# A change to a kernel

A Trainium2 kernel in raw Bass. Each change is traced through the code before it is run; then its result is given, and at the end why.

## The inputs

From the reference program:

~~~python
kernel_name = 'mk_dlrm_tower_d1_rec_r8_4d5736'
~~~

The reference program's inputs, by name, type and shape:

~~~text
dense_ctx: float32 [512, 16]
ids: int32 [512, 32]
tbl_0: float32 [1250, 256]
tbl_1: float32 [1000, 256]
tbl_2: float32 [1000, 256]
tbl_3: float32 [1250, 256]
tbl_4: float32 [1250, 256]
tbl_5: float32 [1000, 256]
tbl_6: float32 [1000, 256]
tbl_7: float32 [12500, 256]
tbl_8: float32 [1000, 256]
tbl_9: float32 [1000, 256]
tbl_10: float32 [1250, 256]
tbl_11: float32 [12500, 256]
tbl_12: float32 [1000, 256]
tbl_13: float32 [1000, 256]
tbl_14: float32 [1250, 256]
tbl_15: float32 [1000, 256]
tbl_16: float32 [1250, 256]
tbl_17: float32 [1250, 256]
tbl_18: float32 [12500, 256]
tbl_19: float32 [1000, 256]
tbl_20: float32 [1000, 256]
tbl_21: float32 [1250, 256]
tbl_22: float32 [1250, 256]
tbl_23: float32 [1000, 256]
tbl_24: float32 [1000, 256]
tbl_25: float32 [1000, 256]
tbl_26: float32 [12500, 256]
tbl_27: float32 [1000, 256]
tbl_28: float32 [12500, 256]
tbl_29: float32 [1250, 256]
tbl_30: float32 [12500, 256]
tbl_31: float32 [1250, 256]
W_top1: float32 [512, 512]
b_top1: float32 [512]
W_top2: float32 [512, 256]
b_top2: float32 [256]
W_top3: float32 [256, 1]
~~~

## The kernel

This version passes the check below.

~~~python
from contextlib import ExitStack
import concourse.bass as bass
from concourse import mybir
P = 128
F = 32
D = 256
B = 512
DENSE = 16
H1, H2 = 512, 256
KD = D // P
FH = 4
HOT_ROWS = 1000
HP, HC = 125, 8
HH = HC // 2
UNIT = 32
FS = P // UNIT
SLOTS = F // FS
PAIRS = SLOTS // 2
TILE = 128
TILES = B // TILE
UNITS = TILE // UNIT
HOT_B = B - TILE
EX = P // F
GROUPS = UNIT // EX
QJ = F // EX
N1, N2 = H1 // P, H2 // P
HI, LO = 0, 1
def dlrm_program(nc, tables, row_ids, row_base, hot_ids, hot_row_number, dense_t, identity,
                 w1, w1_dense, b1, w2, b2, w3, y):
    f32, f32r, i32 = mybir.dt.float32, mybir.dt.float32r, mybir.dt.int32
    ACT = mybir.ActivationFunctionType
    ALU = mybir.AluOpType
    with ExitStack() as ctx:
        def sb(name, shape, dt=f32):
            return ctx.enter_context(nc.sbuf_tensor(name, shape, dt))
        def ps(name, shape):
            return ctx.enter_context(nc.psum_tensor(name, shape, f32))
        def sem(name):
            return ctx.enter_context(nc.semaphore(name))
        ids_sb = sb("ids_sb", [P, TILES * UNITS * SLOTS], i32)
        base_sb = sb("base_sb", [P, TILES * UNITS * SLOTS], i32)
        row_idx = sb("row_idx", [P, TILES * UNITS * SLOTS], i32)
        tile_idx = sb("tile_idx", [P, UNITS * SLOTS], i32)
        hot_ids_sb = sb("hot_ids_sb", [HP, FH, HOT_B], i32)
        hot_row_sb = sb("hot_row_sb", [HP, HC])
        one_hot = sb("one_hot", [HP, 2, HC, HOT_B], f32r)
        hot_table = sb("hot_table", [HP, 2, 2, HC, D], f32r)
        hot_t = sb("hot_t", [P, KD, HOT_B, FH])
        ident = sb("ident", [P, P])
        emb = sb("emb", [P, UNITS * SLOTS, D])
        emb_t = sb("emb_t", [P, 2, 2, KD, UNIT, F], f32r)
        feat = sb("feat", [P, QJ, B])
        dense_sb = sb("dense_sb", [DENSE, B])
        w1_sb = sb("w1_sb", [P, QJ, H1])
        w1_dense_sb = sb("w1_dense_sb", [DENSE, H1])
        w2_sb = sb("w2_sb", [P, N1, H2])
        w3_sb = sb("w3_sb", [P, N2])
        b1_sb = sb("b1_sb", [P, N1])
        b2_sb = sb("b2_sb", [P, N2])
        h1 = sb("h1", [P, N1, TILE])
        h2 = sb("h2", [P, N2, TILE])
        y_sb = sb("y_sb", [1, B])
        def staged(f, half):
            words = HH * D
            place = w1_sb[0:HP, :, :].rearrange("p a b -> p (a b)")
            return place[:, (f % 2 * 2 + half) * words:(f % 2 * 2 + half + 1) * words]
        def hot_part(f, half, part):
            return hot_table[:, f % 2, part, half * HH:(half + 1) * HH, :].rearrange("p k d -> p (k d)")
        tr_ps = [ps(f"tr_ps{i}", [P, KD, UNIT, 2 * FS]) for i in range(2)]
        dots_ps = ps("dots_ps", [P, GROUPS, 2, P])
        top_ps = [ps(f"top_ps{i}", [P, 4, TILE]) for i in range(2)]
        def hot_ps(c):
            return top_ps[c][:, 0:HOT_B // TILE, :].rearrange("p a b -> p (a b)")
        ids_loaded = sem("ids_loaded")
        hot_row_loaded = sem("hot_row_loaded")
        hot_ids_loaded = [sem(f"hot_ids_loaded{f}") for f in range(FH)]
        table_loaded = [[sem(f"table_loaded{f}_{half}") for half in range(2)] for f in range(FH)]
        ident_loaded = sem("ident_loaded")
        biases_loaded = sem("biases_loaded")
        weights_loaded = sem("weights_loaded")
        idx_based = sem("idx_based")
        idx_ready = sem("idx_ready")
        units_begun = sem("units_begun")
        gathered = [[sem(f"gathered{u}_{p}") for p in range(PAIRS)] for u in range(UNITS)]
        one_hot_ready = sem("one_hot_ready")
        hi_split = sem("hi_split")
        lo_split = sem("lo_split")
        hot_done = sem("hot_done")
        hot_copied = sem("hot_copied")
        transposed = sem("transposed")
        pair_hi = sem("pair_hi")
        pair_lo = sem("pair_lo")
        hot_hi = sem("hot_hi")
        hot_lo = sem("hot_lo")
        dots_done = sem("dots_done")
        hi_lo_out = sem("hi_lo_out")
        extracted = sem("extracted")
        l1_done = sem("l1_done")
        h1_ready = sem("h1_ready")
        l2_done = sem("l2_done")
        h2_ready = sem("h2_ready")
        l3_done = sem("l3_done")
        y_ready = sem("y_ready")
        y_stored = sem("y_stored")
        WEIGHT_LOADS = 4 + QJ
        block = ctx.enter_context(nc.Block())
        @block.sync
        def _(sp):
            sp.dma_start(ids_sb[:], row_ids).then_inc(ids_loaded, 16)
            sp.dma_start(base_sb[:], row_base).then_inc(ids_loaded, 16)
            sp.dma_start(hot_row_sb[:], hot_row_number).then_inc(hot_row_loaded, 16)
            for f in range(FH):
                if f < 2:
                    sp.dma_start(hot_ids_sb[:, f, :], hot_ids[f].partition_broadcast(HP)).then_inc(hot_ids_loaded[f], 16)
            for f in range(FH):
                if f >= 2:
                    sp.dma_start(hot_ids_sb[:, f, :], hot_ids[f].partition_broadcast(HP)).then_inc(hot_ids_loaded[f], 16)
                    sp.wait_ge(lo_split, 2 * (f - 1))
                first_row = tables.shape[0] - (FH - f) * HOT_ROWS
                table = tables[first_row:first_row + HOT_ROWS, :].rearrange("(p h k) d -> h p (k d)", h=2, k=HH)
                for half in range(2):
                    if f > 0:
                        sp.wait_ge(transposed, (f - 1) * PAIRS + half + 2)
                    sp.dma_start(staged(f, half), table[half]).then_inc(table_loaded[f][half], 16)
                if f == 0:
                    sp.dma_start(ident[:], identity).then_inc(ident_loaded, 16)
            sp.dma_start(dense_sb[:], dense_t).then_inc(weights_loaded, 16)
            sp.dma_start(w1_dense_sb[:], w1_dense).then_inc(weights_loaded, 16)
            sp.dma_start(w2_sb[:], w2).then_inc(weights_loaded, 16)
            sp.dma_start(w3_sb[:], w3).then_inc(weights_loaded, 16)
            sp.dma_start(b1_sb[:], b1).then_inc(biases_loaded, 16)
            sp.dma_start(b2_sb[:], b2).then_inc(biases_loaded, 16)
            sp.wait_ge(lo_split, 2 * FH)
            for j in range(QJ):
                sp.wait_ge(transposed, (UNITS - 1) * PAIRS + 1 + j // 2)
                sp.dma_start(w1_sb[:, j, :], w1[:, j, :]).then_inc(weights_loaded, 16)
            sp.wait_ge(y_ready, TILES)
            sp.dma_start(y, y_sb[:]).then_inc(y_stored, 16)
            sp.wait_ge(y_stored, 16)
        @block.gpsimd
        def _(pool):
            def gather_tile(t, t_first):
                for u in range(UNITS):
                    pool.wait_ge(idx_ready, t * UNITS + u + 1)
                    if not t_first:
                        pool.wait_ge(transposed, ((t - 1) * UNITS + u + 1) * PAIRS)
                    pool.sem_inc(units_begun, 1)
                    for s in range(SLOTS if t_first else SLOTS - 1):
                        slot = u * SLOTS + s
                        nc.gpsimd.indirect_dma_start(
                            emb[:, slot, :], None, tables,
                            bass.IndirectOffsetOnAxis(tile_idx[:, slot:slot + 1], 0),
                        ).then_inc(gathered[u][s // 2], 16)
            gather_tile(0, True)
            for t in range(1, TILES):
                gather_tile(t, False)
        @block.tensor
        def _(pe):
            def select_hot(f, c):
                if c == 0:
                    pe.wait_ge(one_hot_ready, f + 1)
                if f > 0:
                    pe.wait_ge(hot_copied, (f - 1) * KD + c + 1)
                for half in range(2):
                    if c == 0:
                        pe.wait_ge(lo_split, 2 * f + half + 1)
                    for part in (HI, LO):
                        for k in range(half * HH, (half + 1) * HH):
                            last = nc.tensor.matmul(hot_ps(c), hot_table[:, f % 2, part, k, c * P:(c + 1) * P],
                                                    one_hot[:, f % 2, k, :], start=(part == HI and k == 0),
                                                    stop=(part == LO and k == HC - 1))
                last.then_inc(hot_done, 1)
            def transpose_pair(t, u, p, t_first=False):
                if p < PAIRS - 1:
                    pe.wait_ge(gathered[u][p], 32 * t + 32)
                else:
                    pe.wait_ge(gathered[u][p], 16 * t + 32)
                if not (t_first and u == 0 and p < 2):
                    pe.wait_ge(pair_lo, (t * UNITS + u) * PAIRS + p - 1)
                slots = (2 * p, 2 * p + 1) if p < PAIRS - 1 or t_first else (2 * p,)
                for s in slots:
                    for c in range(KD):
                        last = nc.tensor.transpose(tr_ps[p % 2][:, c, :, (s % 2) * FS:(s % 2 + 1) * FS],
                                                   emb[:, u * SLOTS + s, c * P:(c + 1) * P], ident[:])
                last.then_inc(transposed, 1)
            def products(n, u, hot=True):
                pe.wait_ge(pair_lo, (n + 1) * PAIRS)
                if hot:
                    pe.wait_ge(hot_lo, n - UNITS + 1)
                if not (isinstance(n, int) and n == 0):
                    pe.wait_ge(extracted, n)
                for g in range(GROUPS):
                    for c in range(KD):
                        group = emb_t[:, u % 2, :, c, g * EX:(g + 1) * EX, :].rearrange("p a e f -> p a (e f)")
                        last = nc.tensor.matmul(dots_ps[:, g, :, :], group[:, HI, :], group,
                                                start=(c == 0), stop=(c == KD - 1))
                last.then_inc(dots_done, 1)
            def layer1_dense(t, m, start):
                return nc.tensor.matmul(top_ps[m % 2][:, m // 2, :], w1_dense_sb[:, m * P:(m + 1) * P],
                                        dense_sb[:, t * TILE:(t + 1) * TILE], start=start, stop=not start)
            def layer1(t, m, dense_before=False):
                if m == 0:
                    pe.wait_ge(weights_loaded, WEIGHT_LOADS * 16)
                    pe.wait_ge(extracted, (t + 1) * UNITS)
                if m >= 2:
                    pe.wait_ge(h1_ready, t * N1 + m - 1)
                out = top_ps[m % 2][:, m // 2, :]
                for j in range(QJ):
                    nc.tensor.matmul(out, w1_sb[:, j, m * P:(m + 1) * P], feat[:, j, t * TILE:(t + 1) * TILE],
                                     start=(j == 0), stop=False)
                last = layer1_dense(t, m, False)
                last.then_inc(l1_done, 1)
            def layer2(t):
                pe.wait_ge(h1_ready, (t + 1) * N1)
                for m in range(N2):
                    for k in range(N1):
                        last = nc.tensor.matmul(top_ps[m % 2][:, 2, :], w2_sb[:, k, m * P:(m + 1) * P],
                                                h1[:, k, :], start=(k == 0), stop=(k == N1 - 1))
                    last.then_inc(l2_done, 1)
            def layer3(t):
                pe.wait_ge(h2_ready, (t + 1) * N2)
                for k in range(N2):
                    last = nc.tensor.matmul(top_ps[0][0:1, 3, :], w3_sb[:, k:k + 1], h2[:, k, :],
                                            start=(k == 0), stop=(k == N2 - 1))
                last.then_inc(l3_done, 1)
            def first_tile():
                for u in range(UNITS):
                    transpose_pair(0, u, 0, True)
                    transpose_pair(0, u, 1, True)
                    if u > 0:
                        products(u - 1, u - 1, False)
                    select_hot(u, 0)
                    transpose_pair(0, u, 2, True)
                    transpose_pair(0, u, 3, True)
                    select_hot(u, 1)
            def unit(t, u, hot_before=True):
                transpose_pair(t, u, 0)
                transpose_pair(t, u, 1)
                products(t * UNITS + u - 1, (u - 1) % UNITS, hot_before)
                if u == 1:
                    layer1(t - 1, 0)
                if u == 2:
                    layer1(t - 1, 2)
                if u == 3:
                    layer2(t - 1)
                transpose_pair(t, u, 2)
                transpose_pair(t, u, 3)
                if u == 1:
                    layer1(t - 1, 1)
                if u == 2:
                    layer1(t - 1, 3)
                if u == 3:
                    layer3(t - 1)
            pe.wait_ge(ident_loaded, 16)
            first_tile()
            unit(1, 0, False)
            for u in range(1, UNITS):
                unit(1, u)
            for t in range(2, TILES):
                for u in range(UNITS):
                    unit(t, u)
            products(TILES * UNITS - 1, UNITS - 1)
            for m in range(N1):
                layer1(TILES - 1, m)
            layer2(TILES - 1)
            layer3(TILES - 1)
        def blocks_out(part, t, u, e):
            for q in range(EX):
                src = dots_ps[e * F:(e + 1) * F, :, part, e * F + q * QJ:e * F + (q + 1) * QJ]
                dst = feat[q * F:(q + 1) * F, :, t * TILE + u * UNIT:t * TILE + (u + 1) * UNIT]
                yield dst.rearrange("i j (g e) -> i g j e", e=EX)[:, :, :, e], src
        def pair_copies(part, u, p, t_first):
            n = 2 * FS if p < PAIRS - 1 or t_first else FS
            dst = emb_t[:, u % 2, part, :, :, 2 * p * FS:2 * p * FS + n]
            return dst.rearrange("p c e f -> p (c e) f"), tr_ps[p % 2][:, :, :, 0:n].rearrange("p c e f -> p (c e) f")
        def hot_view(part, u):
            return emb_t[:, u % 2, part, :, :, F - FH:F]
        def hot_unit(t, u):
            return hot_t[:, :, (t - 1) * TILE + u * UNIT:(t - 1) * TILE + (u + 1) * UNIT, :]
        @block.scalar
        def _(act):
            def split_table(f):
                for half in range(2):
                    act.wait_ge(table_loaded[f][half], 16)
                    if f >= 2 and half == 0:
                        act.wait_ge(hot_done, (f - 1) * KD)
                    nc.scalar.copy(hot_part(f, half, HI), staged(f, half)).then_inc(hi_split, 1)
            def copy_hot(f, c):
                act.wait_ge(hot_done, f * KD + c + 1)
                nc.scalar.copy(hot_t[:, c, :, f], hot_ps(c)).then_inc(hot_copied, 1)
            def hi_pair(t, u, p, t_first=False):
                act.wait_ge(transposed, (t * UNITS + u) * PAIRS + p + 1)
                dst, src = pair_copies(HI, u, p, t_first)
                nc.scalar.copy(dst, src).then_inc(pair_hi, 1)
            def hi_hot(t, u):
                nc.scalar.copy(hot_view(HI, u), hot_unit(t, u)).then_inc(hot_hi, 1)
            def extract(n, t, u):
                act.wait_ge(dots_done, n + 1)
                for e in range(EX):
                    for dst, src in blocks_out(LO, t, u, e):
                        last = nc.scalar.copy(dst, src)
                    last.then_inc(hi_lo_out, 1)
            def relu1(t, m):
                act.wait_ge(l1_done, t * N1 + m + 1)
                nc.scalar.activation(h1[:, m, :], top_ps[m % 2][:, m // 2, :], ACT.Relu,
                                     bias=b1_sb[:, m:m + 1]).then_inc(h1_ready, 1)
            def relu2(t):
                for m in range(N2):
                    act.wait_ge(l2_done, t * N2 + m + 1)
                    nc.scalar.activation(h2[:, m, :], top_ps[m % 2][:, 2, :], ACT.Relu,
                                         bias=b2_sb[:, m:m + 1]).then_inc(h2_ready, 1)
            def copy_y(t):
                act.wait_ge(l3_done, t + 1)
                nc.scalar.copy(y_sb[:, t * TILE:(t + 1) * TILE], top_ps[0][0:1, 3, :]).then_inc(y_ready, 1)
            def first_tile():
                for u in range(UNITS):
                    hi_pair(0, u, 0, True)
                    if u == 0:
                        split_table(0)
                    hi_pair(0, u, 1, True)
                    if u > 0:
                        extract(u - 1, 0, u - 1)
                    copy_hot(u, 0)
                    hi_pair(0, u, 2, True)
                    hi_pair(0, u, 3, True)
                    if u < UNITS - 1:
                        split_table(u + 1)
                    copy_hot(u, 1)
            def unit(t, u):
                hi_pair(t, u, 0)
                hi_pair(t, u, 1)
                hi_hot(t, u)
                if u == 0:
                    hi_pair(t, u, 2)
                    hi_pair(t, u, 3)
                extract(t * UNITS + u - 1, t if u > 0 else t - 1, (u - 1) % UNITS)
                if u == 1:
                    relu1(t - 1, 0)
                if u == 2:
                    relu1(t - 1, 2)
                if u == 3:
                    relu2(t - 1)
                if u > 0:
                    hi_pair(t, u, 2)
                    hi_pair(t, u, 3)
                if u == 1:
                    relu1(t - 1, 1)
                if u == 2:
                    relu1(t - 1, 3)
                if u == 3:
                    copy_y(t - 1)
            first_tile()
            act.wait_ge(hot_copied, FH * KD)
            act.wait_ge(biases_loaded, 32)
            for t in range(1, TILES):
                for u in range(UNITS):
                    unit(t, u)
            extract(TILES * UNITS - 1, TILES - 1, UNITS - 1)
            for m in range(N1):
                relu1(TILES - 1, m)
            relu2(TILES - 1)
            copy_y(TILES - 1)
        @block.vector
        def _(dve):
            def refill_indices(t, u):
                nc.vector.tensor_copy(tile_idx[:, u * SLOTS:(u + 1) * SLOTS],
                                      row_idx[:, (t * UNITS + u) * SLOTS:(t * UNITS + u + 1) * SLOTS]).then_inc(idx_ready, 1)
            def build_one_hot(f):
                dve.wait_ge(hot_ids_loaded[f], 16)
                if f >= 2:
                    dve.wait_ge(hot_done, (f - 1) * KD)
                for k in range(HC):
                    last = nc.vector.tensor_scalar(one_hot[:, f % 2, k, :], hot_ids_sb[:, f, :],
                                                   hot_row_sb[:, k:k + 1], None, ALU.is_equal)
                last.then_inc(one_hot_ready, 1)
            def split_table(f):
                for half in range(2):
                    dve.wait_ge(hi_split, 2 * f + half + 1)
                    nc.vector.tensor_tensor(hot_part(f, half, LO), staged(f, half),
                                            hot_part(f, half, HI).bitcast(f32), ALU.subtract).then_inc(lo_split, 1)
            def lo_pair(t, u, p, t_first=False):
                dve.wait_ge(pair_hi, (t * UNITS + u) * PAIRS + p + 1)
                dst, src = pair_copies(LO, u, p, t_first)
                hi, _ = pair_copies(HI, u, p, t_first)
                nc.vector.tensor_tensor(dst, src, hi.bitcast(f32), ALU.subtract).then_inc(pair_lo, 1)
            def lo_hot(t, u):
                dve.wait_ge(hot_hi, (t - 1) * UNITS + u + 1)
                nc.vector.tensor_tensor(hot_view(LO, u), hot_unit(t, u), hot_view(HI, u).bitcast(f32),
                                        ALU.subtract).then_inc(hot_lo, 1)
            def extract(n, t, u):
                for e in range(EX):
                    dve.wait_ge(hi_lo_out, n * EX + e + 1)
                    for dst, src in blocks_out(HI, t, u, e):
                        last = nc.vector.scalar_tensor_tensor(out=dst, in0=src, scalar=0.5, in1=dst,
                                                              op0=ALU.mult, op1=ALU.add)
                last.then_inc(extracted, 1)
            def unit(t, u, more):
                lo_pair(t, u, 0)
                lo_pair(t, u, 1)
                lo_hot(t, u)
                if u > 0:
                    extract(t * UNITS + u - 1, t, u - 1)
                lo_pair(t, u, 2)
                lo_pair(t, u, 3)
                if u == 0:
                    extract(t * UNITS - 1, t - 1, UNITS - 1)
                if more:
                    refill_indices(t + 1, u)
            def first_tile():
                for u in range(UNITS):
                    lo_pair(0, u, 0, True)
                    if u == 0:
                        split_table(0)
                    lo_pair(0, u, 1, True)
                    if u > 0:
                        extract(u - 1, 0, u - 1)
                    lo_pair(0, u, 2, True)
                    lo_pair(0, u, 3, True)
                    refill_indices(1, u)
                    if u < UNITS - 1:
                        split_table(u + 1)
                    if u + 2 < FH:
                        build_one_hot(u + 2)
            dve.wait_ge(ids_loaded, 32)
            nc.vector.tensor_tensor(row_idx[:], ids_sb[:], base_sb[:], ALU.add).then_inc(idx_based, 1)
            dve.wait_ge(idx_based, 1)
            for u in range(UNITS):
                refill_indices(0, u)
            dve.wait_ge(hot_row_loaded, 16)
            build_one_hot(0)
            build_one_hot(1)
            first_tile()
            for t in range(1, TILES - 1):
                for u in range(UNITS):
                    unit(t, u, True)
            for u in range(UNITS):
                unit(TILES - 1, u, False)
            extract(TILES * UNITS - 1, TILES - 1, UNITS - 1)
def kernel(**inputs):
    import numpy as np
    import concourse.bacc as bacc
    from concourse.bass_utils import run_bass_kernel_spmd
    tables = [np.asarray(inputs[f"tbl_{f}"]) for f in range(F)]
    hot = [f for f in range(F) if tables[f].shape[0] == HOT_ROWS][:FH]
    order = [f for f in range(F) if f not in hot] + hot
    ids = np.asarray(inputs["ids"])
    row_ids = ids[:, order].reshape(TILES * UNITS, UNIT, SLOTS, FS).transpose(1, 3, 0, 2).reshape(P, -1)
    starts = np.cumsum([0] + [tables[f].shape[0] for f in order[:-1]]).astype(np.int32)
    row_base = np.broadcast_to(starts.reshape(SLOTS, FS).T[None, :, None, :], (UNIT, FS, TILES * UNITS, SLOTS))
    w_top1 = np.asarray(inputs["W_top1"])
    pairs = F * (F - 1) // 2
    slot = np.argsort(order)
    w1 = np.zeros((EX, F, QJ, H1), w_top1.dtype)
    for a, b in (np.triu_indices(F, k=1), np.triu_indices(F, k=1)[::-1]):
        w1[slot[b] // QJ, slot[a], slot[b] % QJ] = w_top1[:pairs]
    def chunks(w, n):
        return np.asarray(w).reshape(n, P, -1).transpose(1, 0, 2)
    arrays = {
        "tables": np.concatenate([tables[f] for f in order], axis=0),
        "row_ids": row_ids,
        "row_base": row_base.reshape(P, -1),
        "hot_ids": ids[TILE:, hot].T,
        "hot_row_number": np.arange(HOT_ROWS, dtype=np.float32).reshape(HP, HC),
        "dense_t": np.asarray(inputs["dense_ctx"]).T,
        "identity": np.eye(P, dtype=np.float32),
        "w1": w1.reshape(P, QJ, H1),
        "w1_dense": w_top1[pairs:],
        "b1": chunks(inputs["b_top1"], N1)[:, :, 0],
        "w2": chunks(inputs["W_top2"], N1),
        "b2": chunks(inputs["b_top2"], N2)[:, :, 0],
        "w3": chunks(inputs["W_top3"], N2)[:, :, 0],
    }
    arrays = {name: np.ascontiguousarray(a) for name, a in arrays.items()}
    nc = bacc.Bacc("TRN2", target_bir_lowering=False, num_devices=1)
    aps = {name: nc.dram_tensor(name, a.shape, mybir.dt.from_np(a.dtype), kind="ExternalInput").ap()
           for name, a in arrays.items()}
    y = nc.dram_tensor("y", (1, B), mybir.dt.float32, kind="ExternalOutput").ap()
    dlrm_program(nc, y=y, **aps)
    result = run_bass_kernel_spmd(nc, [arrays], core_ids=[0])
    return result.results[0]["y"].reshape(B, 1)
~~~

## The check

Each version is built for the chip and then run in the instruction-level simulator with its race detector on. The run must end, and the outputs must be finite and agree with the reference within bounds. A version can fail by a data race, a semaphore race, a deadlock, NaN or inf, wrong values, a read of memory that it has not written, or a refusal by the build. The simulator fills memory that was never written with NaN and refuses most reads of bytes that still belong to an earlier tile. The race detector takes semaphore waits and drains, with what follows from them, as order. Queue order serves between TensorE's matmuls and transposes, except in the row-tile case below; on another engine it does not order a compute instruction's write after an earlier compute instruction's read, whatever the distance. It also counts as data races, when nothing orders them, two engines on one PSUM bank and 32-partition quadrant, reads included; two matmuls from different row tiles of one tiling mode into one bank and quadrant; and two Pool instructions in which different Q7 cores both read or both write the same 16 partitions, the cores being counted from each operand's start partition. A wait on an engine's compute instruction covers its earlier compute instructions. Most reads of SBUF or PSUM bytes last written under another tensor's name are refused, padding included.

## Change 1, to the kernel above

~~~diff
--- before.py
+++ after.py
@@ -40,7 +40,6 @@
         ids_sb = sb("ids_sb", [P, TILES * UNITS * SLOTS], i32)
         base_sb = sb("base_sb", [P, TILES * UNITS * SLOTS], i32)
         row_idx = sb("row_idx", [P, TILES * UNITS * SLOTS], i32)
-        tile_idx = sb("tile_idx", [P, UNITS * SLOTS], i32)
         hot_ids_sb = sb("hot_ids_sb", [HP, FH, HOT_B], i32)
         hot_row_sb = sb("hot_row_sb", [HP, HC])
         one_hot = sb("one_hot", [HP, 2, HC, HOT_B], f32r)
@@ -79,8 +78,6 @@
         biases_loaded = sem("biases_loaded")
         weights_loaded = sem("weights_loaded")
         idx_based = sem("idx_based")
-        idx_ready = sem("idx_ready")
-        units_begun = sem("units_begun")
         gathered = [[sem(f"gathered{u}_{p}") for p in range(PAIRS)] for u in range(UNITS)]
         one_hot_ready = sem("one_hot_ready")
         hi_split = sem("hi_split")
@@ -107,7 +104,6 @@
         @block.sync
         def _(sp):
             sp.dma_start(ids_sb[:], row_ids).then_inc(ids_loaded, 16)
-            sp.dma_start(base_sb[:], row_base).then_inc(ids_loaded, 16)
             sp.dma_start(hot_row_sb[:], hot_row_number).then_inc(hot_row_loaded, 16)
             for f in range(FH):
                 if f < 2:
@@ -139,30 +135,25 @@
             sp.wait_ge(y_stored, 16)
         @block.gpsimd
         def _(pool):
-            def gather_tile(t, t_first):
-                for u in range(UNITS):
-                    pool.wait_ge(idx_ready, t * UNITS + u + 1)
-                    if not t_first:
+            pool.wait_ge(idx_based, 1)
+            for t in range(TILES):
+                for u in range(UNITS):
+                    if t > 0:
                         pool.wait_ge(transposed, ((t - 1) * UNITS + u + 1) * PAIRS)
-                    pool.sem_inc(units_begun, 1)
-                    for s in range(SLOTS if t_first else SLOTS - 1):
-                        slot = u * SLOTS + s
+                    for s in range(SLOTS if t == 0 else SLOTS - 1):
+                        column = (t * UNITS + u) * SLOTS + s
                         nc.gpsimd.indirect_dma_start(
-                            emb[:, slot, :], None, tables,
-                            bass.IndirectOffsetOnAxis(tile_idx[:, slot:slot + 1], 0),
+                            emb[:, u * SLOTS + s, :], None, tables,
+                            bass.IndirectOffsetOnAxis(row_idx[:, column:column + 1], 0),
                         ).then_inc(gathered[u][s // 2], 16)
-            gather_tile(0, True)
-            for t in range(1, TILES):
-                gather_tile(t, False)
         @block.tensor
         def _(pe):
             def select_hot(f, c):
-                if c == 0:
-                    pe.wait_ge(one_hot_ready, f + 1)
                 if f > 0:
                     pe.wait_ge(hot_copied, (f - 1) * KD + c + 1)
                 for half in range(2):
                     if c == 0:
+                        pe.wait_ge(one_hot_ready, 2 * f + half + 1)
                         pe.wait_ge(lo_split, 2 * f + half + 1)
                     for part in (HI, LO):
                         for k in range(half * HH, (half + 1) * HH):
@@ -183,43 +174,48 @@
                         last = nc.tensor.transpose(tr_ps[p % 2][:, c, :, (s % 2) * FS:(s % 2 + 1) * FS],
                                                    emb[:, u * SLOTS + s, c * P:(c + 1) * P], ident[:])
                 last.then_inc(transposed, 1)
-            def products(n, u, hot=True):
+            def products(n):
                 pe.wait_ge(pair_lo, (n + 1) * PAIRS)
-                if hot:
+                if n >= UNITS:
                     pe.wait_ge(hot_lo, n - UNITS + 1)
-                if not (isinstance(n, int) and n == 0):
+                if n > 0:
                     pe.wait_ge(extracted, n)
                 for g in range(GROUPS):
                     for c in range(KD):
-                        group = emb_t[:, u % 2, :, c, g * EX:(g + 1) * EX, :].rearrange("p a e f -> p a (e f)")
+                        group = emb_t[:, n % 2, :, c, g * EX:(g + 1) * EX, :].rearrange("p a e f -> p a (e f)")
                         last = nc.tensor.matmul(dots_ps[:, g, :, :], group[:, HI, :], group,
                                                 start=(c == 0), stop=(c == KD - 1))
                 last.then_inc(dots_done, 1)
-            def layer1_dense(t, m, start):
-                return nc.tensor.matmul(top_ps[m % 2][:, m // 2, :], w1_dense_sb[:, m * P:(m + 1) * P],
-                                        dense_sb[:, t * TILE:(t + 1) * TILE], start=start, stop=not start)
+            def layer1_dense(t, m):
+                if t == 0 and m == 0:
+                    pe.wait_ge(weights_loaded, WEIGHT_LOADS * 16)
+                if t > 0 and m == 0:
+                    pe.wait_ge(y_ready, t)
+                nc.tensor.matmul(top_ps[m % 2][:, m // 2, :], w1_dense_sb[:, m * P:(m + 1) * P],
+                                 dense_sb[:, t * TILE:(t + 1) * TILE], start=True, stop=False)
             def layer1(t, m, dense_before=False):
-                if m == 0:
-                    pe.wait_ge(weights_loaded, WEIGHT_LOADS * 16)
-                    pe.wait_ge(extracted, (t + 1) * UNITS)
+                out = top_ps[m % 2][:, m // 2, :]
                 if m >= 2:
                     pe.wait_ge(h1_ready, t * N1 + m - 1)
-                out = top_ps[m % 2][:, m // 2, :]
+                if not dense_before:
+                    layer1_dense(t, m)
+                if m == 0:
+                    pe.wait_ge(extracted, (t + 1) * UNITS)
                 for j in range(QJ):
-                    nc.tensor.matmul(out, w1_sb[:, j, m * P:(m + 1) * P], feat[:, j, t * TILE:(t + 1) * TILE],
-                                     start=(j == 0), stop=False)
-                last = layer1_dense(t, m, False)
+                    last = nc.tensor.matmul(out, w1_sb[:, j, m * P:(m + 1) * P], feat[:, j, t * TILE:(t + 1) * TILE],
+                                            start=False, stop=(j == QJ - 1))
                 last.then_inc(l1_done, 1)
             def layer2(t):
-                pe.wait_ge(h1_ready, (t + 1) * N1)
                 for m in range(N2):
                     for k in range(N1):
+                        if m == 0 and k % (N1 - 1) == 0:
+                            pe.wait_ge(h1_ready, (t + 1) * N1 - (1 if k == 0 else 0))
                         last = nc.tensor.matmul(top_ps[m % 2][:, 2, :], w2_sb[:, k, m * P:(m + 1) * P],
                                                 h1[:, k, :], start=(k == 0), stop=(k == N1 - 1))
                     last.then_inc(l2_done, 1)
             def layer3(t):
-                pe.wait_ge(h2_ready, (t + 1) * N2)
                 for k in range(N2):
+                    pe.wait_ge(h2_ready, t * N2 + k + 1)
                     last = nc.tensor.matmul(top_ps[0][0:1, 3, :], w3_sb[:, k:k + 1], h2[:, k, :],
                                             start=(k == 0), stop=(k == N2 - 1))
                 last.then_inc(l3_done, 1)
@@ -228,15 +224,16 @@
                     transpose_pair(0, u, 0, True)
                     transpose_pair(0, u, 1, True)
                     if u > 0:
-                        products(u - 1, u - 1, False)
+                        products(u - 1)
                     select_hot(u, 0)
                     transpose_pair(0, u, 2, True)
                     transpose_pair(0, u, 3, True)
-                    select_hot(u, 1)
-            def unit(t, u, hot_before=True):
+                    if u < UNITS - 1:
+                        select_hot(u, 1)
+            def unit(t, u):
                 transpose_pair(t, u, 0)
                 transpose_pair(t, u, 1)
-                products(t * UNITS + u - 1, (u - 1) % UNITS, hot_before)
+                products(t * UNITS + u - 1)
                 if u == 1:
                     layer1(t - 1, 0)
                 if u == 2:
@@ -245,6 +242,8 @@
                     layer2(t - 1)
                 transpose_pair(t, u, 2)
                 transpose_pair(t, u, 3)
+                if t == 1 and u == 0:
+                    select_hot(FH - 1, 1)
                 if u == 1:
                     layer1(t - 1, 1)
                 if u == 2:
@@ -253,15 +252,14 @@
                     layer3(t - 1)
             pe.wait_ge(ident_loaded, 16)
             first_tile()
-            unit(1, 0, False)
-            for u in range(1, UNITS):
-                unit(1, u)
-            for t in range(2, TILES):
+            for t in range(1, TILES):
                 for u in range(UNITS):
                     unit(t, u)
-            products(TILES * UNITS - 1, UNITS - 1)
+            products(TILES * UNITS - 1)
+            for m in range(2):
+                layer1_dense(TILES - 1, m)
             for m in range(N1):
-                layer1(TILES - 1, m)
+                layer1(TILES - 1, m, m < 2)
             layer2(TILES - 1)
             layer3(TILES - 1)
         def blocks_out(part, t, u, e):
@@ -279,6 +277,7 @@
             return hot_t[:, :, (t - 1) * TILE + u * UNIT:(t - 1) * TILE + (u + 1) * UNIT, :]
         @block.scalar
         def _(act):
+            act.dma_start(base_sb[:], row_base).then_inc(ids_loaded, 16)
             def split_table(f):
                 for half in range(2):
                     act.wait_ge(table_loaded[f][half], 16)
@@ -325,15 +324,17 @@
                     hi_pair(0, u, 3, True)
                     if u < UNITS - 1:
                         split_table(u + 1)
-                    copy_hot(u, 1)
+                        copy_hot(u, 1)
             def unit(t, u):
                 hi_pair(t, u, 0)
                 hi_pair(t, u, 1)
-                hi_hot(t, u)
                 if u == 0:
                     hi_pair(t, u, 2)
                     hi_pair(t, u, 3)
                 extract(t * UNITS + u - 1, t if u > 0 else t - 1, (u - 1) % UNITS)
+                if t == 1 and u == 0:
+                    copy_hot(FH - 1, 1)
+                    act.wait_ge(hot_copied, FH * KD)
                 if u == 1:
                     relu1(t - 1, 0)
                 if u == 2:
@@ -343,6 +344,7 @@
                 if u > 0:
                     hi_pair(t, u, 2)
                     hi_pair(t, u, 3)
+                hi_hot(t, u)
                 if u == 1:
                     relu1(t - 1, 1)
                 if u == 2:
@@ -350,7 +352,6 @@
                 if u == 3:
                     copy_y(t - 1)
             first_tile()
-            act.wait_ge(hot_copied, FH * KD)
             act.wait_ge(biases_loaded, 32)
             for t in range(1, TILES):
                 for u in range(UNITS):
@@ -362,14 +363,12 @@
             copy_y(TILES - 1)
         @block.vector
         def _(dve):
-            def refill_indices(t, u):
-                nc.vector.tensor_copy(tile_idx[:, u * SLOTS:(u + 1) * SLOTS],
-                                      row_idx[:, (t * UNITS + u) * SLOTS:(t * UNITS + u + 1) * SLOTS]).then_inc(idx_ready, 1)
-            def build_one_hot(f):
-                dve.wait_ge(hot_ids_loaded[f], 16)
-                if f >= 2:
-                    dve.wait_ge(hot_done, (f - 1) * KD)
-                for k in range(HC):
+            def build_one_hot(f, half):
+                if half == 0:
+                    dve.wait_ge(hot_ids_loaded[f], 16)
+                    if f >= 2:
+                        dve.wait_ge(hot_done, (f - 1) * KD)
+                for k in range(half * HH, (half + 1) * HH):
                     last = nc.vector.tensor_scalar(one_hot[:, f % 2, k, :], hot_ids_sb[:, f, :],
                                                    hot_row_sb[:, k:k + 1], None, ALU.is_equal)
                 last.then_inc(one_hot_ready, 1)
@@ -394,18 +393,16 @@
                         last = nc.vector.scalar_tensor_tensor(out=dst, in0=src, scalar=0.5, in1=dst,
                                                               op0=ALU.mult, op1=ALU.add)
                 last.then_inc(extracted, 1)
-            def unit(t, u, more):
+            def unit(t, u):
                 lo_pair(t, u, 0)
                 lo_pair(t, u, 1)
-                lo_hot(t, u)
                 if u > 0:
                     extract(t * UNITS + u - 1, t, u - 1)
                 lo_pair(t, u, 2)
                 lo_pair(t, u, 3)
                 if u == 0:
                     extract(t * UNITS - 1, t - 1, UNITS - 1)
-                if more:
-                    refill_indices(t + 1, u)
+                lo_hot(t, u)
             def first_tile():
                 for u in range(UNITS):
                     lo_pair(0, u, 0, True)
@@ -414,27 +411,23 @@
                     lo_pair(0, u, 1, True)
                     if u > 0:
                         extract(u - 1, 0, u - 1)
+                    if 2 <= u + 1 < FH:
+                        build_one_hot(u + 1, 0)
                     lo_pair(0, u, 2, True)
                     lo_pair(0, u, 3, True)
-                    refill_indices(1, u)
-                    if u < UNITS - 1:
+                    if u + 1 < FH:
                         split_table(u + 1)
-                    if u + 2 < FH:
-                        build_one_hot(u + 2)
+                    if 2 <= u + 1 < FH:
+                        build_one_hot(u + 1, 1)
             dve.wait_ge(ids_loaded, 32)
             nc.vector.tensor_tensor(row_idx[:], ids_sb[:], base_sb[:], ALU.add).then_inc(idx_based, 1)
-            dve.wait_ge(idx_based, 1)
-            for u in range(UNITS):
-                refill_indices(0, u)
             dve.wait_ge(hot_row_loaded, 16)
-            build_one_hot(0)
-            build_one_hot(1)
+            for f, half in ((0, 0), (0, 1), (1, 0), (1, 1)):
+                build_one_hot(f, half)
             first_tile()
-            for t in range(1, TILES - 1):
-                for u in range(UNITS):
-                    unit(t, u, True)
-            for u in range(UNITS):
-                unit(TILES - 1, u, False)
+            for t in range(1, TILES):
+                for u in range(UNITS):
+                    unit(t, u)
             extract(TILES * UNITS - 1, TILES - 1, UNITS - 1)
 def kernel(**inputs):
     import numpy as np
~~~

### Trace

1. Hunks in order.
   - `tile_idx`, `idx_ready` and `units_begun` go.
   - The `base_sb` load moves from SP to ACT, still on `ids_loaded`.
   - Pool waits `idx_based` once and takes offsets straight from `row_idx`.
   - `select_hot` waits `one_hot_ready` per half.
   - `products` takes only `n`.
   - `layer1_dense` becomes the starting matmul of each layer 1 group in `top_ps`, with a `y_ready` wait.
   - `layer2` and `layer3` waits become finer.
   - `select_hot(3, 1)` and `copy_hot(3, 1)` move into unit (1, 0).
   - `hi_hot` and `lo_hot` move later in a unit.
   - `build_one_hot` is split in halves and placed elsewhere.
   - The last tile issues two dense matmuls early.

2. Indices. Could the gathers read `row_idx` too soon? DVE does `wait_ge(ids_loaded, 32)`, the full sum of one SP and one ACT DMA, so no partial mix satisfies it. The add then increments `idx_based`, and Pool waits for 1. `row_idx` has 4*4*8 = 128 columns; the last column used is (3*4+3)*8+6 = 126. It is never rewritten, so no write after read exists. The dropped DVE wait on `idx_based` guarded only the refills, which are gone.

3. Gather destinations. For t=1, u=0 Pool waits `transposed` >= 4, all four pairs of unit (0,0), before rewriting `emb` slots 0 to 6. Do the counts on `gathered` match? Pairs 0 to 2 get 32 per tile, and PE waits 32t+32. Pair 3 gets 32 and then 16 per tile; PE waits 16t+32, so 48 at t=1. Tile t+1's DMAs start only after PE passed tile t's wait, so two tiles never fill one count. This closes by `pool.wait_ge(transposed, ...)`.

4. One-hot counts. DVE increments in order f0h0, f0h1, f1h0, f1h1 (values 1 to 4), then f2h0 and f2h1 at u=1 (5, 6), and f3h0 and f3h1 at u=2 (7, 8). PE waits 2f+half+1, which agrees. Rewriting slot 0 for f=2 waits `hot_done` >= 2, both columns of f=0. For f=3 it waits 4, both columns of f=1. Half 1 follows on the same queue behind that wait.

5. Can the earlier build on DVE block the first tile? At u=1 `build_one_hot(2, 0)` needs `hot_done` 2, which PE gives at the end of u=0, and hot ids 2, which SP issues after `transposed` 3, also in u=0. At u=2 `build_one_hot(3, 0)` needs `hot_done` 4. `select_hot(1, 1)` in PE's u=1 gives that and needs `hot_copied` 2, which ACT reaches at u=0. Hot ids 3 follow SP's `transposed` 7, reached in u=1. Then `select_hot(2, 0)` needs `one_hot_ready` 6 and `lo_split` 6. DVE reaches both at the end of its u=1, with table 2 loaded after `transposed` 7. `select_hot(3, 0)` needs 8 and 8; table 3 waits `transposed` 11, which PE reaches in u=2 before it. No cycle shows here.

6. Unit (1, 0).
   - PE does transposes 17 and 18, then `products(3)` (`pair_lo` 16, `extracted` 3), then transposes 19 and 20 (`pair_lo` 17 and 18), then `select_hot(3, 1)` with `hot_copied` 6.
   - ACT does the four `hi_pair`s, `extract(3)` on `dots_done` 4, `copy_hot(3, 1)` on `hot_done` 8, the wait `hot_copied` 8, then `hi_hot`.
   - DVE does four `lo_pair`s, `extract(3)`, then `lo_hot` on `hot_hi` 1.
   - Every wait points back to something issuable, so the unit ends. The one-hot and table operands of `select_hot(3, 1)` were waited for in its c=0 call and are not rewritten afterwards.

7. Is `hi_hot(1, 0)` safe as a same-engine read of `hot_t`? The VectorE page of the Trainium skill warns that the automatic DRAIN after every op does not make same-engine read-after-write safe, for a ScalarE accumulator output too. Here `act.wait_ge(hot_copied, FH * KD)` stands between; eight copies give exactly 8.

8. The moved hot copies write `emb_t[u%2]` columns 28 to 31. Pair 3 after tile 0 writes only 24 to 27. The old reader is `products(n-2)`; `hi_hot` follows `extract(n-1)`, whose `dots_done` wait of n covers it. `lo_hot` comes behind `hot_hi`. `products(n)` waits `hot_lo` n-3: 1 for n=4, 5 for n=8, 12 for n=15. In unit (1, 1) the `products(4)` needs `hot_lo` 1, which comes at the end of DVE's unit (1, 0). For unit (2, 0), `products(7)` needs `hot_lo` 4, at the end of DVE's unit (1, 3). `hi_hot(1, 3)` precedes `copy_y`, and its own predecessors are PE's transposes, `products(6)` and `layer2(0)`, already issued. Closed.

9. `top_ps` accumulation. The PSUM page states that a starting matmul clears bits over the whole bank × quadrant and that later non-starting ones add where bits are set. Dense (start) for m=0 fills bank 0 columns 0 to 127; four matmuls then add there, and nothing else starts in that bank between. For t=3, dense m=0 uses bank 0 and dense m=1 bank 1, then `layer1(3, 0, True)` and `(3, 1, True)` add without any start. `layer1(3, 2)` starts bank 0 only after group 0 is finished and read (`h1_ready` 13). The sum is intact.

10. Bank collisions with ACT. The earlier dense at t=0, m=0 no longer comes behind `extracted` 4: could it meet `copy_hot(3, c)` reading `top_ps`? `products(4)` precedes it in unit (1, 1), and `hot_lo` 1 follows `hot_hi` 1, which follows ACT's wait for `hot_copied` 8. Both banks are free. For t>0, bank 0's last reader is `copy_y(t-1)`, covered by `pe.wait_ge(y_ready, t)`. Bank 1's last reader is `relu2` m=1, covered by `layer3`'s second `h2_ready` wait. `y_ready` 3 for the tail comes from ACT's unit (3, 3), before it needs any tail result. For m=2 and m=3, `h1_ready` stands before the dense call.

11. Dense inputs: `weights_loaded` 128 = 8 loads is waited at t=0, m=0, before any dense read. Row tiles: the 16-row dense matmul and the 128-row ones are not two row tiles of one mode, so TensorE order serves, and m=0 and m=1 differ in bank.

12. `layer2(t)`: m=0, k=0 waits 4t+3, so relus 0 to 2 are done and bank 0 has no reader; relu 3 reads bank 1. k=1 and k=2 read `h1` slices already written; k=3 waits 4t+4 before `h1[:, 3]`. m=1 into bank 1 comes after that. `layer3` k=0 waits 2t+1: `relu2` m=0 has left bank 0, and m=1 reads bank 1; k=1 waits 2t+2 before `h2[:, 1]`.

13. Apart from the `base_sb` load, the operands keep their engines and memories. Removed names have no remaining use: `dense_before` is used, and `products` is called with one argument throughout.

14. No fault was found. The riskiest new access is the dense starting matmul into `top_ps` ahead of the `extracted` wait. It is closed by `pe.wait_ge(y_ready, t)` and, for t=0, by `pe.wait_ge(hot_lo, n - UNITS + 1)` in `products(4)`. The forecast is a pass, with some doubt left for the many reordered waits.

Verdict before the run: it passes the check (chance of passing: 91 in 100).

### Result

The version passed the check.

## Why change 1 passed

A near version failed with a data race:

~~~text
PsumBankConflict: PSUM bank conflict (core 0): PE WRITE(top_ps0) and the earlier Activation READ(top_ps0) both use PSUM bank 6, partitions 0-31, and nothing orders them: the earlier instruction is Activation instruction #373 and engine PE is only synchronized with Activation instructions through #372.
Prior Instruction I-1996 : ACT Activation wait:S[l1_done]>=15 out=[dt.float32@h1_set+256:[[512, 128], [1, 128]]] in=[dt.float32@top_ps0_set+128:[[512, 128], [1, 128]], dt.float32@b1_sb_set+2:[[4, 128], [1, 1]], 1, 0] func=ActivationFunctionType.Relu  update:S[h1_ready]++1
[cut]
~~~

From that version to this one:

~~~diff
--- before.py
+++ after.py
@@ -209,6 +209,6 @@
                 for m in range(N2):
                     for k in range(N1):
-                        if m == 0:
-                            pe.wait_ge(h1_ready, t * N1 + k + 1)
+                        if m == 0 and k % (N1 - 1) == 0:
+                            pe.wait_ge(h1_ready, (t + 1) * N1 - (1 if k == 0 else 0))
                         last = nc.tensor.matmul(top_ps[m % 2][:, 2, :], w2_sb[:, k, m * P:(m + 1) * P],
                                                 h1[:, k, :], start=(k == 0), stop=(k == N1 - 1))
~~~

The place that breaks most easily is the start of `layer2`, where PE begins writing `top_ps[0][:, 2, :]`. In the last tile the m=2 relu reads `top_ps[0][:, 1, :]`, another column range of the same bank, shortly before.

The rule comes from the check and the PSUM page: two engines on one bank and 32-partition quadrant conflict, whatever the columns.

The near version waited `h1_ready` >= `t * N1 + k + 1`, which is 13 for t=3, k=0. Its last earlier wait, in `layer1(3, 3)`, was 14, the m=1 relu. The message fits: the relu that waits `l1_done` >= 15 is t=3, m=2, Activation #373, and PE is synchronized only through #372. The PE write is likely `layer2`'s first matmul, as the message does not name it.

Here k=0 waits `(t + 1) * N1 - 1` = 15, so the m=2 relu has finished. The m=3 relu reads `top_ps1`; k=3 waits 16 before `h1[:, 3, :]` is read and before m=1 writes that bank. Before the change, `pe.wait_ge(h1_ready, (t + 1) * N1)` covered all four. The earlier dense start is held by `pe.wait_ge(y_ready, t)`, or by `hot_lo` 1 at t=0.

On a chip. No chip run of this version is shown, and a pass in the simulator leaves that open.

The trace in hindsight. The forecast was right. Step 12 holds the decisive count: 4t+3 before k=0, 4t+4 before k=3, so both banks have lost their relu readers before PE writes them. The near version's message bears out that this was a real risk, though the closing step ranked the dense start higher.

Step 9 is false in "four matmuls then add there": `QJ = F // EX` is 32 // 4 = 8, so eight add. Step 11 is false in "`weights_loaded` 128 = 8 loads": `WEIGHT_LOADS = 4 + QJ` is 12, so the wait is 192, met by the four plain loads and eight `w1` loads. Step 10 is false in "no longer comes behind `extracted` 4": `products(4)` comes before that dense matmul in unit (1, 1) and itself waits `extracted` 4 through `pe.wait_ge(extracted, n)`; only the last tile's early dense matmuls run ahead of their tile's full `extracted` count. None of these changes the conclusion. The pass settles, for the checker, the doubt over the reordered waits.

To carry over. When one wait before a matmul group is split into finer ones, check that the first still covers every other engine's read of the output's PSUM bank, in any columns, besides the operand that each later wait guards.
